# A change to a kernel

A Trainium2 kernel in raw Bass. Each change is traced through the code before it is run; then its result is given, and at the end why.

## The inputs

From the reference program:

~~~python
kernel_name = 'mk_flamingo_gated_d1_seqx_r4_2958f5'
~~~

The reference program's inputs, by name, type and shape:

~~~text
x: float32 [16, 256, 256]
ctx_1024: float32 [16, 256, 256]
g_xattn: float32 [1]
g_ffn: float32 [1]
L0_xattn_igate_w: float32 [8, 768]
L0_xattn_igate_b: float32 [8]
L0_xattn_fgate_w: float32 [8, 768]
L0_xattn_fgate_b: float32 [8]
L0_xattn_ln_scale: float32 [256]
L0_ffn_gate_w: float32 [256, 8]
L0_ffn_ew1: float32 [8, 256, 512]
L0_ffn_ew2: float32 [8, 256, 512]
L0_ffn_ew3: float32 [8, 512, 256]
L0_ffn_sw1: float32 [256, 512]
L0_ffn_sw2: float32 [256, 512]
L0_ffn_sw3: float32 [512, 256]
~~~

## The kernel

This version passes the check below. Parts that the changes do not touch are left out, as marked.

~~~python
from contextlib import ExitStack
import concourse.bass as bass
from concourse import mybir
F32 = mybir.dt.float32
F16 = mybir.dt.float16
BF16 = mybir.dt.bfloat16
I32 = mybir.dt.int32
U32 = mybir.dt.uint32
ALU = mybir.AluOpType
ACT = mybir.ActivationFunctionType
AX = mybir.AxisListType
P = 128
LN_EPS = 1e-5
DEN_EPS = 1e-6
MASKED = -1e30
def at(n, count=1):
    return bass.ds(n, count)
def wait_from(eng, sem, value):
    if isinstance(value, int) and value <= 0:
        return
    eng.wait_ge(sem, value)
class Steps:
    def __init__(self, eng, sem, base=0):
        self.eng, self.sem, self.base, self.n = eng, sem, base, 0
    def then(self, instruction):
        instruction.then_inc(self.sem, 1)
        self.n += 1
        self.eng.wait_ge(self.sem, self.base + self.n)
def stepped(eng, unroll, total, step):
    for u in range(unroll):
        step(u, u, 0)
    with eng.Fori(1, total // unroll) as i:
        for u in range(unroll):
            step(unroll * i + u, u, i)
def looped(eng, unroll, first, end, step):
    with eng.Fori(0, (end - first) // unroll) as i:
        for u in range(unroll):
            step(unroll * i + (first + u), (first + u) % unroll, i + (first + u) // unroll)
def flamingo_block(nc, x, ctx_in, g_xattn, g_ffn, igate_w, igate_b, fgate_w, fgate_b, ln_scale,
                   gate_w, ew1, ew2, ew3, sw1, sw2, sw3, out):
# ... lines 41 to 46 stand in the diff
    TT = B * TPB
    C = D // P
    HPC = NH // C
    BH = B * NH
    assert BH == P and DH == 32 and HID == 4 * P and TPB == 2
    QK_SCALE = DH ** -0.5
    KH = HID // P
    PIECE = C * HID
    PIECES = 3 * (E + 1)
    TOP = 2
    NT = (TOP * TT * P + E * (P - 1)) // P
    ROW = 2 * D + 32
    es = ExitStack()
    with es:
        def sb(name, shape, dt, stack=es):
            return stack.enter_context(nc.sbuf_tensor(name, shape, dt))
        def sem(name):
            return es.enter_context(nc.semaphore(name))
# ... lines 65 to 67 left out
        qk = nc.dram_tensor("qk_split", [B, 2, 2, NH, DH, S], F16, kind="Internal").ap()
        slots = nc.dram_tensor("slots", [NT * P, ROW // 2], U32, kind="Internal").ap()
        am = nc.dram_tensor("gate_parts", [3, 2, BH, S], BF16, kind="Internal").ap()
        ident = sb("ident", [P, P], F32)
        ident_h = sb("ident_h", [P, P], F16)
# ... lines 73 to 75 left out
        xs = sb("xs", [P, TT, D], F32)
        half = sb("half", [P, TT], F32)
        small = sb("small", [P, 8, TT], F32)
        mean = sb("mean", [P, TT], F32)
        rstd = sb("rstd", [P, TT], F32)
        stats = sb("stats", [P, TT, 6], F32)
        gains = sb("gains", [P, 2], F32)
        gains_in = sb("gains_in", [P, 2], F32)
        ps = es.enter_context(nc.psum_tensor("ps", [P, 8, 512], F32))
        early = ExitStack()
        with early:
# ... lines 87 to 93 stand in the diff
            gw_tmp = sb("gw_tmp", [P, C, 2 * NH], F32, early)
            c_raw = sb("c_raw", [P, 4, TPB, D], F32, early)
            qn = sb("qn", [P, 2, TPB, D], F32, early)
            split = sb("split", [P, 2, 2, 2, C, S], F16, early)
            g_tok = sb("g_tok", [P, TPB, 2, BH], F32, early)
            bias = sb("bias", [P, 2], F32, early)
            ones = sb("ones", [P, S], F32, early)
            zf = sb("zf", [P, S], F32, early)
            zt = sb("zt", [P, S], F32, early)
            lf = sb("lf", [P, S], F32, early)
            cs = sb("cs", [P, S], F32, early)
            am32 = sb("am32", [P, 2, S], F32, early)
            am_r = sb("am_r", [P, 2, S], F32, early)
            am_p = sb("am_p", [P, 3, 2, S], BF16, early)
            nd = sb("nd", [P, S], F32, early)
            en_h = sb("en_h", [P, S], F32, early)
            en = sb("en", [P, TPB, BH], F32, early)
            ks = sb("ks", [3 * DH, 2, NH, S], F16, early)
            qs = sb("qs", [3 * DH, 2, NH, S], F16, early)
            a_rows = sb("a_rows", [6, 2, NH, S], BF16, early)
# ... lines 114 to 120 stand in the diff
        xr = xr_w[:].bitcast(F16)
        stage = sb("stage", [P, 2, PIECE], F32)
        xt = sb("xt", [P, 2, 2 * D], F16)
        slot_i = sb("slot_i", [P, TOP, TT], U32)
        tile_e = sb("tile_e", [P, NT], I32)
        routing = ExitStack()
        with routing:
            xn = sb("xn", [P, 2, D], F32, routing)
            rg = sb("rg", [P, C, E], F32, routing)
            rg16 = sb("rg16", [P, 2, C, E], F16, routing)
# ... lines 131 to 148 left out
        rows = rows_w[:].bitcast(F16)
        act_g = sb("act_g", [P, 2, HID], F32)
        hid = sb("hid", [P, 2, HID], F32)
        hid_t = sb("hid_t", [P, 2, 2, HID], F16)
        y = sb("y", [P, 2, D], F32)
        meta = xr_w[:, :, D:ROW // 2].bitcast(F32)
        gates_ps = ps[:, 4, :].rearrange("p (t g n) -> p t g n", t=TPB, g=2)
        x_in = [sem(f"x_in{u}") for u in range(4)]
        c_in = [sem(f"c_in{u}") for u in range(4)]
        gw_in, vec_in = sem("gw_in"), sem("vec_in")
        consts, pool_step, half_set = sem("consts"), sem("pool_step"), sem("half_set")
        gw_tr, gw_ready = sem("gw_tr"), sem("gw_ready")
        var_ready, rstd_ready = sem("var_ready"), sem("rstd_ready")
        qn_ready, q_tr, k_tr, hi_ready, lo_ready = (sem(n) for n in ("qn_ready", "q_tr", "k_tr", "hi_ready", "lo_ready"))
        split_out = [sem(f"split_out{u}") for u in range(2)]
        gates_done, v_ready = sem("gates_done"), sem("v_ready")
        g_copied, g_tr, exp_ready, ln_ready, nabs_ready = (sem(n) for n in ("g_copied", "g_tr", "exp_ready", "ln_ready", "nabs_ready"))
        nd_ready, en_ready, en_tr, en_tok = (sem(n) for n in ("nd_ready", "en_ready", "en_tr", "en_tok"))
# ... lines 167 to 175 stand in the diff
        xn_ready, xhi_ready, xlo_ready, row_tr, row_copied, logits_done = (
            sem(n) for n in ("xn_ready", "xhi_ready", "xlo_ready", "row_tr", "row_copied", "logits_done"))
        lg_read, gap_ready, gap_exp, hot_ready, ranks_done = (
            sem(n) for n in ("lg_read", "gap_ready", "gap_exp", "hot_ready", "ranks_done"))
        dve_e, routed, meta_set, scattered = sem("dve_e"), sem("routed"), sem("meta_set"), sem("scattered")
        stage_in = [sem(f"stage_in{u}") for u in range(2)]
        rows_in = [sem(f"rows_in{u}") for u in range(4)]
        piece_hi, piece_lo = sem("piece_hi"), sem("piece_lo")
        x_tr, xt_ready, up1, up2, silu, hid_ready, hid_tr, hid_hi, hid_lo, down_done = (
            sem(n) for n in ("x_tr", "xt_ready", "up1", "up2", "silu", "hid_ready", "hid_tr", "hid_hi", "hid_lo",
                             "down_done"))
        y_ready, y_out = sem("y_ready"), [sem(f"y_out{u}") for u in range(2)]
        ye_ready, add_turn, added = sem("ye_ready"), sem("add_turn"), sem("added")
        block = es.enter_context(nc.Block())
        @block.sync
        def _(sp):
            def load_x(b, u, i):
                wait_from(sp, x_in[u], 16 * i)
                sp.dma_start(xs[:, at(TPB * b, TPB)], x_v[:, at(TPB * b, TPB)]).then_inc(x_in[u], 16)
            def load_ctx(b, u, i):
                wait_from(sp, k_tr, b - 3)
                wait_from(sp, v_ready, b - 3)
                sp.dma_start(c_raw[:, u], c_v[:, at(TPB * b, TPB)]).then_inc(c_in[u], 16)
            stepped(sp, 4, B, load_x)
            stepped(sp, 4, B, load_ctx)
            sp.wait_ge(am_out, 16)
# ... lines 202 to 208 stand in the diff
                                     qk[at(b), which, part].rearrange("o h d s -> d (o h) s")).then_inc(heads_in[u], 16)
                sp.dma_start(m_rows[0:3, u], am[:, 0, at(NH * b, NH), :]).then_inc(heads_in[u], 16)
                sp.dma_start(a_rows[3:6, u], am[:, 1, at(NH * b, NH), :]).then_inc(heads_in[u], 16)
            stepped(sp, 2, B, load_heads)
            def load_piece(src, slot):
                sp.dma_start(stage[:, slot], src).then_inc(stage_in[slot], 16)
            def expert_piece(e, m):
# ... lines 216 to 222 stand in the diff
            for k in (3, 4):
                sp.wait_ge(piece_lo, k - 1)
                load_piece(expert_piece(0, k - 3), k % 2)
            def store_shared(n, p):
                sp.wait_ge(y_ready, n + 1)
                sp.dma_start(out_v[:, at(n)], y[:, p:p + 1]).then_inc(y_out[p], 16)
            def shared_turn(n, u, e, m):
                store_shared(n - 1, (u - 1) % 2)
                sp.wait_ge(piece_lo, n + 3)
                load_piece(expert_piece(e, m), u % 2)
            with sp.Fori(0, 3) as i:
# ... lines 234 to 239 left out
            sp.wait_ge(scattered, 16 * TOP * TT)
            def load_rows(k, u, i):
                wait_from(sp, added, 16 * (k - 3))
                sp.dma_start(rows_w[:, u], slots[at(P * k, P), :]).then_inc(rows_in[u], 16)
# ... lines 244 to 247 left out
            looped(sp, 4, 4, NT - 3, load_rows)
            for k in range(NT - 3, NT):
                load_rows(k, k % 4, k // 4)
            sp.wait_ge(added, 16 * NT)
        @block.gpsimd
        def _(pool):
            order = Steps(pool, pool_step)
            pool.dma_start(gw_rows[0:NH, :], igate_w).then_inc(gw_in, 16)
            pool.dma_start(gw_rows[NH:2 * NH, :], fgate_w).then_inc(gw_in, 16)
            pool.dma_start(gains_in[:, 0:1], g_xattn.unsqueeze(0).partition_broadcast(P)).then_inc(vec_in, 16)
            pool.dma_start(gains_in[:, 1:2], g_ffn.unsqueeze(0).partition_broadcast(P)).then_inc(vec_in, 16)
            pool.dma_start(ln_gain[:], ln_scale.unsqueeze(0).partition_broadcast(P)).then_inc(vec_in, 16)
            for b in range(B):
                pool.dma_start(bias[NH * b:NH * (b + 1), 0:1], igate_b.unsqueeze(1)).then_inc(vec_in, 16)
                pool.dma_start(bias[NH * b:NH * (b + 1), 1:2], fgate_b.unsqueeze(1)).then_inc(vec_in, 16)
# ... lines 263 to 270 left out
            nc.gpsimd.tensor_copy(ident_b[:], ident[:]).then_inc(consts, 1)
            order.then(nc.gpsimd.memset(earlier[:], 1.0))
            order.then(nc.gpsimd.affine_select(out=earlier[:], in_=earlier[:], compare_op=ALU.is_ge, fill=0.0,
                                               base=-1, pattern=[[1, P]], channel_multiplier=-1))
            nc.gpsimd.memset(ones_b[:], 1.0)
            order.then(nc.gpsimd.memset(pad_row[:], 0))
            nc.gpsimd.iota(pad_row[:, D + E:D + E + 1].bitcast(I32), pattern=[[0, 1]], base=TT * P,
                           channel_multiplier=1).then_inc(pad_set, 1)
            pool.wait_ge(pad_set, 1)
            pool.dma_start(slots.rearrange("(t p) r -> p t r", p=P),
                           pad_row[:].unsqueeze(1).broadcast_to([P, NT, ROW // 2])).then_inc(pad_out, 16)
            pool.dma_start(out[TT * P:TT * P + P, :], pad_row[:, 0:D].bitcast(F32)).then_inc(pad_out, 16)
            nc.gpsimd.memset(half[:], -0.5).then_inc(half_set, 1)
# ... lines 284 to 304 stand in the diff
                order.then(nc.gpsimd.iota(count_i[:, 0:columns], pattern=pattern, base=base, channel_multiplier=0))
                order.then(nc.gpsimd.tensor_copy(dst, count_i[:, 0:columns]))
            number(rev[:], E, [[-1, E]], E)
            number(thresh[:], TT, [[P, TT]], 0)
            number(count_f[:], NT, [[1, NT]], 0)
            nc.gpsimd.memset(ones_t[:], 1.0).then_inc(numbers, 1)
            reciprocal_root(3)
            order.then(nc.gpsimd.memset(meta, 0.0))
            nc.gpsimd.iota(xr_w[:, :, D + E:D + E + 1].bitcast(I32), pattern=[[P, TT], [0, 1]], base=0,
                           channel_multiplier=1).then_inc(meta_set, 1)
# ... lines 315 to 324 left out
            def add_rows(k, u, i):
# ... lines 326 to 328 left out
                nc.gpsimd.indirect_dma_start(
                    out=out, out_offset=bass.IndirectOffsetOnAxis(
                        ap=rows_w[:, u, D + E:D + E + 1], axis=0),
                    in_=y[:, u % 2], in_offset=None, compute_op=ALU.add).then_inc(added, 16)
# ... lines 333 to 337 left out
        @block.scalar
        def _(act):
            act.wait_ge(vec_in, 16 * (3 + 2 * B))
            nc.scalar.activation(gains[:], gains_in[:], ACT.Tanh).then_inc(tanh_ready, 1)
# ... lines 342 to 345 left out
            def high(b, u, i):
# ... lines 347 to 350 left out
                nc.scalar.activation(split[:, p, 0, 0], ps[:, p], ACT.Copy).then_inc(hi_ready, 1)
                act.wait_ge(k_tr, b + 1)
                nc.scalar.activation(split[:, p, 1, 0], ps[:, 2 + p], ACT.Copy).then_inc(hi_ready, 1)
                if not isinstance(b, int) or b > 0:
                    store_split(b - 1, 1 - p)
            stepped(act, 4, B, high)
            store_split(B - 1, (B - 1) % 2)
            act.wait_ge(nabs_ready, 1)
            nc.scalar.activation(zt[:], zt[:], ACT.Exp).then_inc(exp_ready, 1)
            act.wait_ge(exp_ready, 1)
# ... lines 361 to 374 stand in the diff
                                     ACT.Copy).then_inc(piece_hi, 1)
            for k in range(3):
                piece_high(k, k % 2, k // 2)
            def copy_rows(n, p):
                act.wait_ge(row_tr, n + 1)
                wait_from(act, logits_done, n - 1)
                nc.scalar.activation(xt[:, p], ps[:, p, 0:D].bitcast(F16), ACT.Copy).then_inc(row_copied, 1)
            def row_high(n, p, i):
                act.wait_ge(xn_ready, n + 1)
                nc.scalar.activation(xr[:, at(n), 0:D].rearrange("p o d -> p (o d)"), xn[:, p], ACT.Copy).then_inc(xhi_ready, 1)
                if not isinstance(n, int) or n > 0:
                    copy_rows(n - 1, 1 - p)
            stepped(act, 2, TT, row_high)
            copy_rows(TT - 1, (TT - 1) % 2)
            act.wait_ge(gap_ready, 1)
            nc.scalar.activation(top[:, 4], top[:, 3], ACT.Exp).then_inc(gap_exp, 1)
            def copy_x(n, p):
                act.wait_ge(x_tr, n + 1)
                wait_from(act, up2, n - 1)
                nc.scalar.activation(xt[:, p], ps[:, 7, 0:D].bitcast(F16), ACT.Copy).then_inc(xt_ready, 1)
            def gate_silu(n, p):
                act.wait_ge(up1, n + 1)
                wait_from(act, hid_ready, n - 1)
                nc.scalar.activation(act_g[:, p], ps[:, p], ACT.Silu).then_inc(silu, 1)
            def hid_high(n, p):
                act.wait_ge(hid_tr, n + 1)
                wait_from(act, down_done, n - 1)
                nc.scalar.activation(hid_t[:, p, 0], ps[:, 4], ACT.Copy).then_inc(hid_hi, 1)
            def expert_y(k, u, i):
# ... lines 404 to 406 left out
                if isinstance(k, int) and k < 2:
                    act.wait_ge(y_out[k], 16 * (TT // 2))
                wait_from(act, added, 16 * (k - 1))
                nc.scalar.activation(y[:, u % 2], ps[:, 5, 0:D], ACT.Copy,
                                     scale=rows_w[:, u, D:D + E].bitcast(F32)[:, at(e)]).then_inc(ye_ready, 1)
# ... lines 412 to 438 left out
        def _(dve):
# ... lines 440 to 446 left out
            nc.vector.tensor_tensor(gw[:, :, 1], gw_sum[:], gw[:, :, 0], ALU.subtract).then_inc(gw_ready, 1)
            def layer_stats(n):
# ... lines 449 to 452 left out
                nc.vector.tensor_scalar(mean[:], small[:, 0], 0.5, None, ALU.mult)
                order.then(nc.vector.scalar_tensor_tensor(small[:, 3], small[:, 1], 0.25, small[:, 1], ALU.mult, ALU.mult))
                order.then(nc.vector.scalar_tensor_tensor(small[:, 4], small[:, 2], 1.0 / D, small[:, 3], ALU.mult, ALU.add))
                nc.vector.tensor_scalar(small[:, 6], small[:, 4], LN_EPS, None, ALU.add).then_inc(var_ready, 1)
                dve.wait_ge(rstd_ready, n)
            def x_stats(b, u, i):
                dve.wait_ge(x_in[u], 16 * i + 16)
                for t in range(TPB):
                    nc.vector.bn_stats(stats[:, at(TPB * b + t)], xs[:, at(TPB * b + t)])
            stepped(dve, 4, B, x_stats)
            order.then(nc.vector.memset(small[:, 7], 0.0))
            layer_stats(1)
            def queries(b, u, i):
                p = u % 2
                wait_from(dve, q_tr, b - 1)
                for t in range(TPB):
                    n = TPB * b + t
                    last = nc.vector.tensor_scalar(qn[:, p, t], xs[:, at(n)].rearrange("p o d -> p (o d)"),
                                                   mean[:, at(n)], rstd[:, at(n)], ALU.subtract, ALU.mult)
                last.then_inc(qn_ready, 1)
            def low(b, u, i):
                p = u % 2
                for w in range(2):
                    dve.wait_ge(hi_ready, 2 * b + w + 1)
                    nc.vector.tensor_tensor(split[:, p, w, 1].rearrange("p c s -> p (c s)"), ps[:, 2 * w + p],
                                            split[:, p, w, 0].rearrange("p c s -> p (c s)"),
                                            ALU.subtract).then_inc(lo_ready, 1)
# ... lines 480 to 482 left out
            stepped(dve, 4, B, queries_and_low)
            dve.wait_ge(gates_done, B)
            nc.vector.tensor_copy(g_tok[:].rearrange("p t g n -> p (t g n)"), ps[:, 4]).then_inc(g_copied, 1)
            dve.wait_ge(g_tr, 1)
            dve.wait_ge(vec_in, 16 * (3 + 2 * B))
            ig, fg = ps[:, 5, 0:S], ps[:, 5, S:2 * S]
            order.then(nc.vector.tensor_scalar(zf[:], fg, bias[:, 1:2], None, ALU.add))
            order.then(nc.vector.scalar_tensor_tensor(zt[:], zf[:], -1.0, zf[:], ALU.mult, ALU.min))
            nc.vector.tensor_scalar(zf[:], zf[:], 0.0, None, ALU.min).then_inc(nabs_ready, 1)
            dve.wait_ge(ln_ready, 1)
            order.then(nc.vector.tensor_tensor(lf[:], zf[:], zt[:], ALU.subtract))
            order.then(nc.vector.tensor_tensor_scan(cs[:], ones[:], lf[:], 0.0, ALU.mult, ALU.add))
            order.then(nc.vector.scalar_tensor_tensor(am32[:, 1], ig, bias[:, 0:1], cs[:], ALU.add, ALU.subtract))
            order.then(nc.vector.tensor_tensor_scan(lf[:], am32[:, 1], am32[:, 1], -3e38, ALU.max, ALU.max))
            nc.vector.tensor_tensor(nd[:], cs[:], lf[:], ALU.add).then_inc(nd_ready, 1)
            order.then(nc.vector.tensor_scalar(am32[:, 0], lf[:], -1.0, None, ALU.mult))
            order.then(nc.vector.tensor_copy(am_p[:, 0], am32[:]))
            order.then(nc.vector.tensor_tensor(am_r[:], am32[:], am_p[:, 0], ALU.subtract))
            order.then(nc.vector.tensor_copy(am_p[:, 1], am_r[:]))
# ... lines 502 to 547 stand in the diff
            nc.vector.tensor_tensor(rg16[:, 1], rg[:], rg16[:, 0], ALU.subtract).then_inc(rg_ready, 1)
            def piece_low(k, slot):
                dve.wait_ge(piece_hi, k + 1)
                nc.vector.tensor_tensor(w16[:, at(k), 1].rearrange("p o n -> p (o n)"), stage[:, slot],
                                        w16[:, at(k), 0].rearrange("p o n -> p (o n)"), ALU.subtract).then_inc(piece_lo, 1)
            for k in range(3):
                piece_low(k, k % 2)
            def row_low(n, p):
                dve.wait_ge(xhi_ready, n + 1)
                nc.vector.tensor_tensor(xr[:, at(n), D:2 * D].rearrange("p o d -> p (o d)"), xn[:, p],
                                        xr[:, at(n), 0:D].rearrange("p o d -> p (o d)"), ALU.subtract).then_inc(xlo_ready, 1)
            def normalise(n, p, i):
                wait_from(dve, xlo_ready, n - 1)
                nc.vector.tensor_scalar(xn[:, p], xs[:, at(n)].rearrange("p o d -> p (o d)"), mean[:, at(n)],
                                        rstd[:, at(n)], ALU.subtract, ALU.mult).then_inc(xn_ready, 1)
                if not isinstance(n, int) or n > 0:
                    row_low(n - 1, 1 - p)
            stepped(dve, 2, TT, normalise)
# ... lines 566 to 568 left out
            by_tile = lambda a: a.unsqueeze(2).broadcast_to([P, TT, E])
            by_expert = lambda a: a.unsqueeze(1).broadcast_to([P, TT, E])
            nc.vector.tensor_copy(lg[:].rearrange("p t e -> p (t e)"), ps[:, 6, 0:TT * E]).then_inc(lg_read, 1)
            dve.wait_ge(lg_read, 1)
            def pick(k, values, best):
                order.then(nc.vector.tensor_reduce(top[:, best], values[:], AX.X, ALU.max))
                order.then(nc.vector.tensor_tensor(tmp[:], values[:], by_tile(top[:, best]), ALU.is_equal))
                order.then(nc.vector.tensor_tensor(tmp[:], tmp[:], by_expert(rev[:]), ALU.mult))
# ... lines 577 to 579 left out
            order.then(nc.vector.scalar_tensor_tensor(lg[:], hot[:, 0], -3e38, lg[:], ALU.mult, ALU.add))
            pick(1, lg, 1)
            nc.vector.tensor_tensor(hot_b[:], hot[:, 0], hot[:, 1], ALU.add).then_inc(hot_ready, 1)
            nc.vector.tensor_tensor(top[:, 3], top[:, 1], top[:, 0], ALU.subtract).then_inc(gap_ready, 1)
            dve.wait_ge(gap_exp, 1)
            order.then(nc.vector.tensor_scalar(top[:, 5], top[:, 4], 1.0, None, ALU.add))
            order.then(nc.vector.reciprocal(top[:, 6], top[:, 5]))
            order.then(nc.vector.tensor_scalar(top[:, 6], top[:, 6], gains[:, 1:2], None, ALU.mult))
            order.then(nc.vector.tensor_tensor(top[:, 7], top[:, 4], top[:, 6], ALU.mult))
            order.then(nc.vector.tensor_tensor(tmp[:], hot[:, 0], by_tile(top[:, 6]), ALU.mult))
            order.then(nc.vector.tensor_tensor(pos[:], hot[:, 1], by_tile(top[:, 7]), ALU.mult))
            dve.wait_ge(meta_set, 1)
            nc.vector.tensor_tensor(meta[:, :, 0:E], tmp[:], pos[:], ALU.add).then_inc(meta_set, 1)
            dve.wait_ge(ranks_done, 1)
            before = ps[:, 6, 0:TT * E].rearrange("p (t e) -> p t e", e=E)
            totals = ps[:, 6, TT * E:2 * TT * E].rearrange("p (t e) -> p t e", e=E)
            for e in range(E):
                last = nc.vector.tensor_tensor_scan(cum[:, :, e], ones_t[:], totals[:, :, e], 0.0, ALU.mult, ALU.add)
# ... lines 598 to 616 left out
            def hid_product(n, p):
# ... lines 618 to 620 left out
                nc.vector.tensor_tensor(hid[:, p], act_g[:, p], ps[:, 2 + p], ALU.mult).then_inc(hid_ready, 1)
            def hid_low(n, p):
                dve.wait_ge(hid_hi, n + 1)
                nc.vector.tensor_tensor(hid_t[:, p, 1], ps[:, 4], hid_t[:, p, 0], ALU.subtract).then_inc(hid_lo, 1)
            def shared_y(n, p, half):
                dve.wait_ge(down_done, n + 1)
                wait_from(dve, y_out[p], 16 * half)
                nc.vector.scalar_tensor_tensor(y[:, p], ps[:, 5, 0:D], gains[:, 1:2],
                                               xs[:, at(n)].rearrange("p o d -> p (o d)"),
                                               ALU.mult, ALU.add).then_inc(y_ready, 1)
# ... lines 631 to 653 left out
        @block.tensor
        def _(pe):
            pe.wait_ge(consts, 1)
            pe.wait_ge(gw_in, 32)
            for k in range(6):
                last = nc.tensor.transpose(ps[:, 5, 2 * NH * k:2 * NH * (k + 1)], gw_rows[:, P * k:P * (k + 1)],
                                           ident[0:2 * NH, 0:2 * NH])
            last.then_inc(gw_tr, 1)
            pe.wait_ge(gw_ready, 1)
            def gate_products(b, p):
                pe.wait_ge(lo_ready, 2 * b + 2)
                for t in range(TPB):
                    terms = [(w, l, c, g) for w in range(2) for c in range(C) for l, g in ((0, 0), (0, 1), (1, 0))]
                    for k, (w, l, c, g) in enumerate(terms):
                        last = nc.tensor.matmul(gates_ps[:, t, :, at(NH * b, NH)], split[:, p, w, l, c, P * t:P * (t + 1)],
                                                gw[:, w, g, c, :].rearrange("p (g h) -> p g h", g=2),
                                                start=k == 0, stop=k == len(terms) - 1)
                last.then_inc(gates_done, 1)
            def turn(b, u, i):
                p = u % 2
                wait_from(pe, lo_ready, 2 * b - 2)
                for done, src, bank in ((q_tr, qn[:, p], p), (k_tr, c_raw[:, u], 2 + p)):
                    if bank < 2:
# ... lines 677 to 679 left out
                    for t in range(TPB):
                        for c in range(C):
                            last = nc.tensor.transpose(ps[:, bank, S * c + P * t:S * c + P * (t + 1)],
                                                       src[:, t, P * c:P * (c + 1)], ident[:])
                    last.then_inc(done, 1)
                if not isinstance(b, int) or b > 0:
                    gate_products(b - 1, 1 - p)
            stepped(pe, 4, B, turn)
            gate_products(B - 1, (B - 1) % 2)
            pe.wait_ge(g_copied, 1)
            for g in range(2):
                for t in range(TPB):
                    last = nc.tensor.transpose(ps[:, 5, S * g + P * t:S * g + P * (t + 1)], g_tok[:, t, g, :], ident[:])
            last.then_inc(g_tr, 1)
            pe.wait_ge(en_ready, 1)
            for t in range(TPB):
                last = nc.tensor.transpose(ps[:, 6, P * t:P * (t + 1)], en_h[:, P * t:P * (t + 1)], ident[:])
            last.then_inc(en_tr, 1)
            pe.wait_ge(consts, 2)
            pe.wait_ge(v_ready, B)
# ... lines 700 to 707 stand in the diff
                    bank = ps[:, 2 * q + j]
                    nc.tensor.matmul(bank[:, 0:S], a_rows[:, u, h, 0:P], m_rows[:, u, h, :], start=True, stop=False,
                                     skip_group_check=True)
                    nc.tensor.matmul(bank[:, S:S + P], a_rows[:, u, h, P:S], m_rows[:, u, h, P:S], start=False,
                                     stop=False, skip_group_check=True)
                    for k in (0, 2):
                        last = nc.tensor.matmul(bank[:, P * k:P * (k + 1)], ident_b[:], causal[:], start=False,
                                                stop=True, skip_group_check=True)
# ... lines 716 to 750 stand in the diff
                view = ps[:, bank, 0:D].bitcast(F16)
                for k in range(2 * C):
                    last = nc.tensor.transpose(view[:, P * k:P * (k + 1)], src[:, P * k:P * (k + 1)], ident_h[:])
                return last
            def logits(n, p):
                pe.wait_ge(row_copied, n + 1)
                terms = [(c, a, g) for c in range(C) for a, g in SPLIT]
                for k, (c, a, g) in enumerate(terms):
                    last = nc.tensor.matmul(ps[:, 6, at(E * n, E)], xt[:, p, D * a + P * c:D * a + P * (c + 1)],
                                            rg16[:, g, c, :], start=k == 0, stop=k == len(terms) - 1)
                last.then_inc(logits_done, 1)
            def row_turn(n, p, i):
                pe.wait_ge(xlo_ready, n + 1)
                wait_from(pe, row_copied, n - 1)
                transpose_rows(p, xr[:, at(n), 0:2 * D].rearrange("p o d -> p (o d)")).then_inc(row_tr, 1)
                if not isinstance(n, int) or n > 0:
                    logits(n - 1, 1 - p)
            stepped(pe, 2, TT, row_turn)
# ... lines 769 to 771 left out
            nc.tensor.matmul(ps[:, 6, 0:TT * E], earlier[:], hot_b[:].rearrange("p t e -> p (t e)"), start=True, stop=True)
            nc.tensor.matmul(ps[:, 6, TT * E:2 * TT * E], ones_b[:], hot_b[:].rearrange("p t e -> p (t e)"), start=True,
# ... lines 774 to 777 left out
            def turn_own(n):
                turn_x(n, xr[:, at(n), 0:2 * D].rearrange("p o d -> p (o d)"))
            def turn_slots(k, u, i):
                pe.wait_ge(rows_in[u], 16 * i + 16)
                turn_x(TT + k, rows[:, u, 0:2 * D])
            def up(n, p, piece):
                pe.wait_ge(xt_ready, n + 1)
                wait_from(pe, hid_ready, n - 1)
                for m, done in ((0, up1), (1, up2)):
                    terms = [(c, a, g) for c in range(C) for a, g in SPLIT]
                    for k, (c, a, g) in enumerate(terms):
                        w = w16[:, at(piece + m), g, HID * c:HID * (c + 1)].rearrange("p o n -> p (o n)")
                        last = nc.tensor.matmul(ps[:, 2 * m + p], xt[:, p, D * a + P * c:D * a + P * (c + 1)], w,
                                                start=k == 0, stop=k == len(terms) - 1)
                    last.then_inc(done, 1)
            def down(n, p, piece):
                pe.wait_ge(hid_lo, n + 1)
                terms = [(c, a, g) for c in range(KH) for a, g in SPLIT]
                for k, (c, a, g) in enumerate(terms):
                    w = w16[:, at(piece + 2), g, D * c:D * (c + 1)].rearrange("p o n -> p (o n)")
                    last = nc.tensor.matmul(ps[:, 5, 0:D], hid_t[:, p, a, P * c:P * (c + 1)], w,
                                            start=k == 0, stop=k == len(terms) - 1)
                last.then_inc(down_done, 1)
            def turn_hid(n, p):
                pe.wait_ge(hid_ready, n + 1)
                wait_from(pe, hid_lo, n)
                for c in range(KH):
                    last = nc.tensor.transpose(ps[:, 4, P * c:P * (c + 1)], hid[:, p, P * c:P * (c + 1)], ident[:])
                last.then_inc(hid_tr, 1)
# ... lines 807 to 828 left out
            def expert_step(k, u, i):
                first, last = (isinstance(k, int) and k == n for n in (0, NT - 1))
# ... lines 831 to 874 left out
~~~

## The check

Each version is built for the chip and then run in the instruction-level simulator with its race detector on. The run must end, and the outputs must be finite and agree with the reference within bounds. A version can fail by a data race, a semaphore race, a deadlock, NaN or inf, wrong values, a read of memory that it has not written, or a refusal by the build. The simulator fills memory that was never written with NaN and refuses most reads of bytes that still belong to an earlier tile. The race detector takes semaphore waits and drains, with what follows from them, as order. Queue order serves between TensorE's matmuls and transposes, except in the row-tile case below; on another engine it does not order a compute instruction's write after an earlier compute instruction's read, whatever the distance. It also counts as data races, when nothing orders them, two engines on one PSUM bank and 32-partition quadrant, reads included; two matmuls from different row tiles of one tiling mode into one bank and quadrant; and two Pool instructions in which different Q7 cores both read or both write the same 16 partitions, the cores being counted from each operand's start partition. A wait on an engine's compute instruction covers its earlier compute instructions. Most reads of SBUF or PSUM bytes last written under another tensor's name are refused, padding included.

## Change 1, to the kernel above

~~~diff
--- before.py
+++ after.py
@@ -41,6 +41,7 @@
     B, S, D = x.shape
     NH = igate_w.shape[0]
     DH = D // NH
+    VW = DH + 2
     E = gate_w.shape[1]
     HID = ew1.shape[2]
     TPB = S // P
@@ -87,7 +88,7 @@
             ln_gain = sb("ln_gain", [P, D], F32, early)
             ident_b = sb("ident_b", [P, P], BF16, early)
             causal = sb("causal", [P, P], BF16, early)
-            v_ext = sb("v_ext", [P, TT, NH, DH + 1], F32, early)
+            v_ext = sb("v_ext", [P, 2, TT, NH, VW], F16, early)
             gw_rows = sb("gw_rows", [2 * NH, 3 * D], F32, early)
             gw_sum = sb("gw_sum", [P, 2, C, 2 * NH], F32, early)
             gw = sb("gw", [P, 2, 2, C, 2 * NH], F16, early)
@@ -114,7 +115,9 @@
             m_rows = sb("m_rows", [6, 2, NH, S], BF16, early)
             decay = sb("decay", [P, 2, 2, 3 * P], F32, early)
             cmat = sb("cmat", [P, 2, 2, 3 * P], F32, early)
-            den = sb("den", [P, 2, TPB, NH], F32, early)
+            c16 = sb("c16", [P, NH // 2, 2, 2, 3 * P], F16, early)
+            den = sb("den", [P, 2, TPB, NH // 2], F32, early)
+            offset = sb("offset", [P, TT], F32, early)
             hbuf = sb("hbuf", [P, TT, D], F32, early)
         w16 = sb("w16", [P, PIECES, 2, PIECE], F16)
         xr_w = sb("xr", [P, TT, ROW // 2], U32)
@@ -167,9 +170,11 @@
         am_ready, am_out = sem("am_ready"), sem("am_out")
         dve_a, dve_b, dve_c, dve_d = (sem(f"dve_{n}") for n in "abcd")
         heads_in = [sem(f"heads_in{u}") for u in range(2)]
-        arg_ready, s_ready, decay_ready, c_ready, h_ready, h_read = (
-            sem(n) for n in ("arg_ready", "s_ready", "decay_ready", "c_ready", "h_ready", "h_read"))
-        h_stats = sem("h_stats")
+        arg_ready, s_ready, decay_ready, c_ready, c_hi, c_lo, h_ready, h_read = (
+            sem(n) for n in ("arg_ready", "s_ready", "decay_ready", "c_ready", "c_hi", "c_lo", "h_ready", "h_read"))
+        gain_set = sem("gain_set")
+        h_stats, v_hi, offset_ready, h_norm, h_gained = (
+            sem(n) for n in ("h_stats", "v_hi", "offset_ready", "h_norm", "h_gained"))
         tanh_ready = sem("tanh_ready")
         pad_set, pad_out = sem("pad_set"), sem("pad_out")
         rg_in, rg_ready, numbers, floats = sem("rg_in"), sem("rg_ready"), sem("numbers"), sem("floats")
@@ -202,7 +207,7 @@
             sp.wait_ge(split_out[0], 16 * (B // 2))
             sp.wait_ge(split_out[1], 16 * (B // 2))
             def load_heads(b, u, i):
-                wait_from(sp, h_ready, NH // 2 * (b - 1))
+                wait_from(sp, s_ready, NH * (b - 1))
                 for dst, which, parts in ((qs, 0, (0, 1, 0)), (ks, 1, (0, 0, 1))):
                     for r, part in enumerate(parts):
                         sp.dma_start(dst[DH * r:DH * (r + 1), u],
@@ -216,7 +221,7 @@
                 w, chunks = ((ew1, C), (ew2, C), (ew3, KH))[m]
                 return w[at(e)].rearrange("e (c p) n -> p (e c) n", c=chunks)
             sp.wait_ge(h_ready, NH // 2 * B)
-            sp.wait_ge(dve_d, 3 * TT)
+            sp.wait_ge(dve_d, 2 * B)
             for k, w in enumerate((sw1, sw2, sw3)):
                 wait_from(sp, piece_lo, k - 1)
                 load_piece(w.rearrange("(c p) n -> p c n", p=P), k % 2)
@@ -284,21 +289,38 @@
             pool.wait_ge(half_set, 1)
             nc.gpsimd.memset(a_rows[:], 1.0)
             nc.gpsimd.memset(m_rows[:], 1.0)
-            nc.gpsimd.memset(v_ext[:, :, :, DH:DH + 1], 1.0).then_inc(consts, 1)
+            nc.gpsimd.memset(v_ext[:, 0, :, :, DH:VW], 1.0)
+            nc.gpsimd.memset(v_ext[:, 1, :, :, DH:VW], 0.0).then_inc(consts, 1)
             def reciprocal_root(n):
                 pool.wait_ge(var_ready, n)
                 nc.gpsimd.tensor_tensor(rstd[:], small[:, 6], half[:], ALU.pow).then_inc(rstd_ready, 1)
             reciprocal_root(1)
             def values(b, u, i):
                 pool.wait_ge(c_in[u], 16 * i + 16)
-                nc.gpsimd.tensor_copy(v_ext[:, at(TPB * b, TPB), :, 0:DH],
-                                      c_raw[:, u].rearrange("p t (h d) -> p t h d", h=NH)).then_inc(v_ready, 1)
+                v = c_raw[:, u].rearrange("p t (h d) -> p t h d", h=NH)
+                v_high, v_low = (v_ext[:, k, at(TPB * b, TPB), :, 0:DH] for k in range(2))
+                nc.gpsimd.tensor_copy(v_high, v).then_inc(v_hi, 1)
+                pool.wait_ge(v_hi, b + 1)
+                nc.gpsimd.tensor_tensor(v_low, v, v_high, ALU.subtract).then_inc(v_ready, 1)
             stepped(pool, 4, B, values)
             pool.wait_ge(am_ready, 1)
             pool.dma_start(am.rearrange("a k n s -> n a k s"), am_p[:]).then_inc(am_out, 16)
+            def mixed_low(b, u, i):
+                for pair in range(NH // 2):
+                    pool.wait_ge(c_hi, NH // 2 * b + pair + 1)
+                    nc.gpsimd.tensor_tensor(c16[:, pair, 1], cmat[:, pair % 2], c16[:, pair, 0],
+                                            ALU.subtract).then_inc(c_lo, 1)
+            stepped(pool, 2, B, mixed_low)
             reciprocal_root(2)
+            def gain(b, u, i):
+                h_b = hbuf[:, at(TPB * b, TPB)]
+                pool.wait_ge(h_norm, b + 1)
+                nc.gpsimd.tensor_tensor(h_b, h_b, ln_gain[:].unsqueeze(1).broadcast_to([P, TPB, D]),
+                                        ALU.mult).then_inc(h_gained, 1)
+            pool.wait_ge(gain_set, 1)
+            stepped(pool, 2, B, gain)
             pool.wait_ge(h_ready, NH // 2 * B)
-            pool.wait_ge(dve_d, 3 * TT)
+            pool.wait_ge(dve_d, 2 * B)
             for c in range(C):
                 pool.dma_start(rg[:, c], gate_w[P * c:P * (c + 1), :]).then_inc(rg_in, 16)
             def number(dst, columns, pattern, base):
@@ -361,14 +383,30 @@
             nc.scalar.activation(zt[:], zt[:], ACT.Ln, bias=1.0).then_inc(ln_ready, 1)
             act.wait_ge(nd_ready, 1)
             nc.scalar.activation(en_h[:], nd[:], ACT.Exp, scale=-1.0).then_inc(en_ready, 1)
-            def decays(b, u, i):
+            def decays(n, q):
+                act.wait_ge(arg_ready, n + 1)
+                wait_from(act, c_ready, 2 * (n - 1))
+                nc.scalar.activation(decay[:, q], ps[:, 2 * q:2 * q + 2, 0:3 * P], ACT.Exp).then_inc(decay_ready, 1)
+            def mixed_high(n, pair):
+                act.wait_ge(c_ready, 2 * n + 2)
+                wait_from(act, h_ready, n - 3)
+                nc.scalar.activation(c16[:, pair, 0], cmat[:, pair % 2], ACT.Copy).then_inc(c_hi, 1)
+            def decays_and_high(b, u, i):
                 for pair in range(NH // 2):
                     n = NH // 2 * b + pair
-                    q = pair % 2
-                    act.wait_ge(arg_ready, n + 1)
-                    wait_from(act, c_ready, n - 1)
-                    nc.scalar.activation(decay[:, q], ps[:, 2 * q:2 * q + 2, 0:3 * P], ACT.Exp).then_inc(decay_ready, 1)
-            stepped(act, 2, B, decays)
+                    decays(n, pair % 2)
+                    if pair or not isinstance(b, int) or b > 0:
+                        mixed_high(n - 1, (pair - 1) % (NH // 2))
+            stepped(act, 2, B, decays_and_high)
+            mixed_high(NH // 2 * B - 1, NH // 2 - 1)
+            act.wait_ge(offset_ready, 1)
+            def normal(b, u, i):
+                for t in range(TPB):
+                    h_n = hbuf[:, at(TPB * b + t)].rearrange("p o d -> p (o d)")
+                    last = nc.scalar.activation(h_n, h_n, ACT.Identity, bias=offset[:, at(TPB * b + t)],
+                                                scale=rstd[:, at(TPB * b + t)])
+                last.then_inc(h_norm, 1)
+            stepped(act, 2, B, normal)
             def piece_high(k, slot, turn):
                 act.wait_ge(stage_in[slot], 16 * turn + 16)
                 nc.scalar.activation(w16[:, at(k), 0].rearrange("p o n -> p (o n)"), stage[:, slot],
@@ -502,46 +540,69 @@
             order.then(nc.vector.tensor_tensor(am32[:], am_r[:], am_p[:, 1], ALU.subtract))
             nc.vector.tensor_copy(am_p[:, 2], am32[:]).then_inc(am_ready, 1)
             dve.wait_ge(en_tr, 1)
-            nc.vector.tensor_copy(en[:].rearrange("p t n -> p (t n)"), ps[:, 6, 0:S]).then_inc(en_tok, 1)
+            nc.vector.tensor_scalar(en[:].rearrange("p t n -> p (t n)"), ps[:, 6, 0:S], DEN_EPS, None,
+                                    ALU.add).then_inc(en_tok, 1)
             dve.wait_ge(en_tok, 1)
-            def mix(b, u, i):
-                chain = Steps(dve, dve_c, 4 * b)
-                for pair in range(NH // 2):
-                    n = NH // 2 * b + pair
-                    q = pair % 2
-                    dve.wait_ge(decay_ready, n + 1)
-                    dve.wait_ge(s_ready, n + 1)
-                    wait_from(dve, h_ready, n - 1)
-                    nc.vector.scalar_tensor_tensor(cmat[:, q], ps[:, 4:6, 0:3 * P], QK_SCALE, decay[:, q],
+            def mix(n, q):
+                dve.wait_ge(decay_ready, n + 1)
+                wait_from(dve, c_lo, n - 1)
+                for j in range(2):
+                    dve.wait_ge(s_ready, 2 * n + j + 1)
+                    nc.vector.scalar_tensor_tensor(cmat[:, q, j], ps[:, 4 + j, 0:3 * P], QK_SCALE, decay[:, q, j],
                                                    ALU.mult, ALU.mult).then_inc(c_ready, 1)
-                dve.wait_ge(h_ready, NH // 2 * (b + 1))
-                h_ps = ps[:, 6:8, 0:NH * (DH + 1)].rearrange("p t (h e) -> p t h e", h=NH)
-                chain.then(nc.vector.scalar_tensor_tensor(den[:, 0], h_ps[:, :, :, DH], -1.0, en[:, :, at(NH * b, NH)],
-                                                          ALU.mult, ALU.max))
-                chain.then(nc.vector.tensor_tensor(den[:, 1], h_ps[:, :, :, DH], den[:, 0], ALU.max))
-                chain.then(nc.vector.tensor_scalar(den[:, 1], den[:, 1], DEN_EPS, None, ALU.add))
-                chain.then(nc.vector.reciprocal(den[:, 0], den[:, 1]))
-                nc.vector.tensor_tensor(hbuf[:, at(TPB * b, TPB)].rearrange("p t (h d) -> p t h d", h=NH),
-                                        h_ps[:, :, :, 0:DH],
-                                        den[:, 0].unsqueeze(3).broadcast_to([P, TPB, NH, DH]),
+            def divide(b, side):
+                m = 2 * b + side
+                chain = Steps(dve, dve_c, 4 * m)
+                dve.wait_ge(h_ready, 2 * (m + 1))
+                h_ps = ps[:, 6 + side, 0:TPB * (NH // 2) * (DH + 1)].rearrange("p (t h e) -> p t h e", t=TPB, h=NH // 2)
+                h_sb = hbuf[:, at(TPB * b, TPB)].rearrange("p t (h d) -> p t h d", h=NH)
+                heads = slice(NH // 2 * side, NH // 2 * (side + 1))
+                chain.then(nc.vector.tensor_copy(den[:, 0], h_ps[:, :, :, DH]))
+                chain.then(nc.vector.scalar_tensor_tensor(den[:, 1], den[:, 0], -1.0, den[:, 0], ALU.mult, ALU.max))
+                chain.then(nc.vector.scalar_tensor_tensor(
+                    den[:, 0], den[:, 1], DEN_EPS, en[:, :, at(NH * b + NH // 2 * side, NH // 2)], ALU.add, ALU.max))
+                chain.then(nc.vector.reciprocal(den[:, 1], den[:, 0]))
+                nc.vector.tensor_tensor(h_sb[:, :, heads], h_ps[:, :, :, 0:DH],
+                                        den[:, 1].unsqueeze(3).broadcast_to([P, TPB, NH // 2, DH]),
                                         ALU.mult).then_inc(h_read, 1)
-                dve.wait_ge(h_read, b + 1)
+            def head_stats(b):
+                dve.wait_ge(h_read, 2 * b + 2)
                 for t in range(TPB):
                     last = nc.vector.bn_stats(stats[:, at(TPB * b + t)], hbuf[:, at(TPB * b + t)])
                 last.then_inc(h_stats, 1)
-            stepped(dve, 2, B, mix)
+            def mix_and_divide(b, u, i):
+                later = not isinstance(b, int) or b > 0
+                for pair in range(NH // 2):
+                    mix(NH // 2 * b + pair, pair % 2)
+                    if later and pair % 2 == 0:
+                        divide(b - 1, pair // 2)
+                    if later and pair == NH // 2 - 1:
+                        head_stats(b - 1)
+            stepped(dve, 2, B, mix_and_divide)
+            for side in range(2):
+                divide(B - 1, side)
+            head_stats(B - 1)
             dve.wait_ge(h_stats, B)
+            dve.wait_ge(tanh_ready, 1)
+            nc.vector.tensor_scalar(ln_gain[:], ln_gain[:], gains[:, 0:1], None, ALU.mult).then_inc(gain_set, 1)
             layer_stats(2)
-            dve.wait_ge(tanh_ready, 1)
-            order.then(nc.vector.tensor_scalar(ln_gain[:], ln_gain[:], gains[:, 0:1], None, ALU.mult))
-            def residual(n, u, i):
-                chain = Steps(dve, dve_d, 3 * n)
-                h_n = hbuf[:, at(n)].rearrange("p o d -> p (o d)")
-                x_n = xs[:, at(n)].rearrange("p o d -> p (o d)")
-                chain.then(nc.vector.scalar_tensor_tensor(h_n, h_n, mean[:, at(n)], ln_gain[:], ALU.subtract, ALU.mult))
-                chain.then(nc.vector.scalar_tensor_tensor(x_n, h_n, rstd[:, at(n)], x_n, ALU.mult, ALU.add))
-                chain.then(nc.vector.bn_stats(stats[:, at(n)], x_n))
-            stepped(dve, 2, TT, residual)
+            nc.vector.scalar_tensor_tensor(offset[:], mean[:], -1.0, rstd[:], ALU.mult, ALU.mult).then_inc(offset_ready, 1)
+            def residual(b):
+                x_b = xs[:, at(TPB * b, TPB)]
+                dve.wait_ge(h_gained, b + 1)
+                nc.vector.tensor_tensor(x_b, x_b, hbuf[:, at(TPB * b, TPB)], ALU.add).then_inc(dve_d, 1)
+            def x1_stats(b):
+                dve.wait_ge(dve_d, b + 1)
+                for t in range(TPB):
+                    last = nc.vector.bn_stats(stats[:, at(TPB * b + t)], xs[:, at(TPB * b + t)])
+                last.then_inc(h_stats, 1)
+            def residual_and_stats(b, u, i):
+                residual(b)
+                if not isinstance(b, int) or b > 0:
+                    x1_stats(b - 1)
+            stepped(dve, 2, B, residual_and_stats)
+            x1_stats(B - 1)
+            dve.wait_ge(h_stats, 2 * B)
             layer_stats(3)
             dve.wait_ge(rg_in, 16 * C)
             order.then(nc.vector.tensor_copy(rg16[:, 0], rg[:]))
@@ -700,8 +761,10 @@
             pe.wait_ge(lo_ready, 2 * B)
             pe.wait_ge(am_ready, 1)
             pe.wait_ge(en_tok, 1)
-            def exponents(b, u, pair):
+            def exponents(b, u, turn, pair):
                 n, q = NH // 2 * b + pair, pair % 2
+                if pair == 0:
+                    pe.wait_ge(heads_in[u], 8 * 16 * (turn + 1))
                 wait_from(pe, decay_ready, n - 1)
                 for j in range(2):
                     h = 2 * pair + j
@@ -716,35 +779,48 @@
                 last.then_inc(arg_ready, 1)
             def scores(b, u, pair):
                 n = NH // 2 * b + pair
-                wait_from(pe, c_ready, n)
                 for j in range(2):
                     h = 2 * pair + j
+                    wait_from(pe, c_ready, 2 * n - 1 + j)
                     nc.tensor.matmul(ps[:, 4 + j, 0:S], ks[:, u, h, 0:P], qs[:, u, h, :], start=True, stop=True)
-                    last = nc.tensor.matmul(ps[:, 4 + j, S:S + P], ks[:, u, h, P:S], qs[:, u, h, P:S], start=True, stop=True)
-                last.then_inc(s_ready, 1)
-            def heads(b, u, pair):
-                n, q = NH // 2 * b + pair, pair % 2
-                pe.wait_ge(c_ready, n + 1)
-                if pair == 0:
-                    wait_from(pe, h_read, b)
+                    nc.tensor.matmul(ps[:, 4 + j, S:S + P], ks[:, u, h, P:S], qs[:, u, h, P:S], start=True,
+                                     stop=True).then_inc(s_ready, 1)
+            def heads(b, pair):
+                n, side = NH // 2 * b + pair, pair // 2
+                pe.wait_ge(c_lo, n + 1)
+                if pair % 2 == 0:
+                    wait_from(pe, h_read, 2 * b + side - 1)
+                bank = ps[:, 6 + side, 0:TPB * (NH // 2) * (DH + 1)].rearrange("p (t h e) -> p t h e", t=TPB, h=NH // 2)
                 for j in range(2):
                     h = 2 * pair + j
-                    cols = slice((DH + 1) * h, (DH + 1) * (h + 1))
-                    v0, v1 = (v_ext[:, at(TPB * b + t), h, :].rearrange("p o e -> p (o e)") for t in range(TPB))
-                    nc.tensor.matmul(ps[:, 6, cols], cmat[:, q, j, 0:P], v0, start=True, stop=True)
-                    nc.tensor.matmul(ps[:, 7, cols], cmat[:, q, j, P:S], v0, start=True, stop=False)
-                    last = nc.tensor.matmul(ps[:, 7, cols], cmat[:, q, j, S:S + P], v1, start=False, stop=True)
+                    for t, blocks in ((0, ((0, 0),)), (1, ((1, 0), (2, 1)))):
+                        terms = [(block, kt, a, g) for block, kt in blocks for a, g in ((0, 0), (0, 1), (1, 0))]
+                        for k, (block, kt, a, g) in enumerate(terms):
+                            last = nc.tensor.matmul(
+                                bank[:, t, h % (NH // 2), :], c16[:, pair, a, j, P * block:P * (block + 1)],
+                                v_ext[:, g, at(TPB * b + kt), h, 0:DH + 1].rearrange("p o e -> p (o e)"),
+                                start=k == 0, stop=k == len(terms) - 1)
                 last.then_inc(h_ready, 1)
-            def attend(b, u, i):
-                pe.wait_ge(heads_in[u], 8 * 16 * (i + 1))
-                exponents(b, u, 0)
-                scores(b, u, 0)
+            def attend(b, u, i, first=False, last=False):
                 for pair in range(NH // 2):
-                    if pair + 1 < NH // 2:
-                        exponents(b, u, pair + 1)
-                        scores(b, u, pair + 1)
-                    heads(b, u, pair)
-            stepped(pe, 2, B, attend)
+                    ahead = (b, u, i, pair + 1) if pair < NH // 2 - 1 else None if last else (b + 1, 1 - u, i + u, 0)
+                    if ahead:
+                        exponents(*ahead)
+                    if pair >= 2 or not first:
+                        heads(b if pair >= 2 else b - 1, (pair - 2) % (NH // 2))
+                    if ahead:
+                        scores(ahead[0], ahead[1], ahead[3])
+            exponents(0, 0, 0, 0)
+            scores(0, 0, 0)
+            attend(0, 0, 0, first=True)
+            attend(1, 1, 0)
+            with pe.Fori(1, B // 2 - 1) as i:
+                for u in range(2):
+                    attend(2 * i + u, u, i)
+            attend(B - 2, 0, B // 2 - 1)
+            attend(B - 1, 1, B // 2 - 1, last=True)
+            for pair in (2, 3):
+                heads(B - 1, pair)
             pe.wait_ge(rg_ready, 1)
             SPLIT = ((0, 0), (0, 1), (1, 0))
             def transpose_rows(bank, src):
~~~

### Trace

1. Hunks, in the diff's order.
   - `VW = DH + 2`.
   - `v_ext` becomes F16 with high and low parts.
   - `c16` and `offset` are added, and `den` is halved.
   - New semaphores: `c_hi`, `c_lo`, `gain_set`, `v_hi`, `offset_ready`, `h_norm`, `h_gained`.
   - SP: `load_heads` waits on `s_ready`, and the stage gate becomes `dve_d, 2 * B`.
   - Pool: padding memsets, split `values`, `mixed_low`, `gain`, and a gate on `dve_d, 2 * B`.
   - Scalar: `decays`, `mixed_high`, `normal`.
   - Vector: DEN_EPS folded into `en`; new `mix`, `divide`, `head_stats`, `residual`, `x1_stats`.
   - Tensor: `exponents` takes the `heads_in` wait, `scores` increments per head, `heads` uses banks 6 and 7 by side, and `attend` is skewed.

2. Sizes. Six transposes of 128 columns cover 3D, so D=256. Then NH=8, B=16, TT=32, S=256, and there are four pairs per b. `v_ext` goes from 32·8·33·4=33792 to 2·32·8·34·2=34816 bytes. `c16` adds 4·2·2·384·2=12288 and `offset` adds 128. The printed early tensors sum to about 156000 bytes and the printed persistent ones to about 36000, near 192000 against roughly 212992. Space is not close to the limit.

3. `v_ext`. Does anything read its columns before they are written? Columns 32 and 33 come from the two memsets, the second of which increments `consts`. PE has `pe.wait_ge(consts, 2)`. Columns 0:32 high are written with `v_hi`, and the low part follows `pool.wait_ge(v_hi, b + 1)` and increments `v_ready`. PE waits `v_ready, B`. Heads read 0:DH+1, all written.

4. Does `load_heads` overwrite rows still in use? For b=2 it waits `s_ready, 8`. Scores increment once per head, so 8 means all scores of b=0, and the exponents of b=0 precede them on PE. `m_rows` and `a_rows` are therefore free too. The ahead call gives (b+1, 1-u, i+u): from b=1, u=1, i=0 it is b=2, slot 0, turn 1, wait 256, which is the second load of slot 0. The last, b=15, is slot 1, turn 7, wait 1024, which equals 8·16·8.

5. `decay` and banks 0..3. Exponents n wait `decay_ready, n - 1`, so n-2 has been read. `decays` n waits `c_ready, 2 * (n - 1)`, both heads of n-2. Scores n, head j, wait 2n-1+j, exactly mix n-1 for head j; with n=1 these are 1 and 2. Bank 4+j is thus released before PE rewrites it. For n=0, bank 4 was freed by `g_copied` and bank 5 by `am_ready`.

6. `cmat` and `c16`. Mix n waits `c_lo, n - 1`, so Pool has read n-2, and Pool had waited for `c_hi` of n-2, so Scalar's read is covered as well. `mixed_high` n waits `h_ready, n - 3`, meaning heads 0..n-4 are done with that slot; at n=4 the value is 1. Pool's low write waits on the `c_hi` that follows. Heads n wait `c_lo, n + 1`.

7. Banks 6 and 7. Divide m=2b+side waits `h_ready, 2 * (m + 1)`: b=0 side 0 gives 2, side 1 gives 4, matching pairs 0,1 and 2,3. Heads rewriting the bank wait `h_read, 2 * b + side - 1`: for b=1 side 0 that is 1, side 1 is 2. Width is 2·4·33=264 columns, inside a bank. Each group opens and closes before the next, so clearing of written bits, as the Trainium skill's PSUM page describes it, harms no open group.

8. Can the skewed pipeline stall? PE position n issues exponents n+1, heads n-2, scores n+1. DVE's divide(b-1,0) follows mix 4b and needs heads 4b-3, issued at position 4b-1 before scores 4b. Divide(b-1,1) follows mix 4b+2 and needs heads 4b-1, issued at position 4b+1 before scores 4b+2. Heads 4b, at position 4b+2, need divide(b-1,0), which by then needs only mix 4b. At the end, heads(15,2) and (15,3) give `h_ready`=64 and `divide(B - 1, side)` proceeds. This section drains.

9. `den` chain. Base 4m with four `then` calls agrees. The chain's first wait in the next divide covers the previous product's read of `den[:, 1]`. `head_stats(b)` waits `h_read, 2 * b + 2`, then `h_stats` reaches 16.

10. Normalisation. `gain_set` follows `tanh_ready`; `offset` follows `rstd_ready` through `layer_stats(2)`. Scalar waits `offset_ready`, Pool waits `h_norm, b + 1`, and DVE waits `h_gained, b + 1`. Every read has a producer wait. Scalar and Pool issue 16 increments each, so DVE gets through all 16 residuals.

11. What is the total of `dve_d`? The old `Steps(dve, dve_d, 3 * n)` made 96 and is removed. The new increment is `nc.vector.tensor_tensor(x_b, ...).then_inc(dve_d, 1)` inside `residual(b)`: first trip b=0 gives 1, b=8 gives 9, b=15 gives 16. `x1_stats` waits `dve_d, b + 1` but increments `h_stats`, which ends at 32 and meets `dve.wait_ge(h_stats, 2 * B)`. So `dve_d` stands at 16.

12. Who waits for more? SP has `sp.wait_ge(dve_d, 2 * B)`, which is 32, before the first `load_piece`. Pool has the same 32 before the `gate_w` DMAs that increment `rg_in`. DVE passes `h_stats` 32, enters `layer_stats(3)`, which waits `rstd_ready, 3`. Pool's `reciprocal_root(3)` stands after the `dve_d` wait, so DVE stops there. Scalar stops at `stage_in`, PE at `rg_ready`.

13. Could an unprinted line add 16? The omitted DVE lines before this point include part of `layer_stats`. The old chain's base 3n required `dve_d` to be zero at the first residual, after two `layer_stats` calls, and those lines are unchanged. Increments later on DVE lie behind the `rstd_ready` wait and cannot be reached.

14. Weighing. Attention order, banks and slot reuse close, and no earlier race or unwritten read shows. The count of `dve_d` falls short of the two waits on every schedule: 16 against 32, with SP, Pool, DVE, Scalar and PE all held. The forecast is a hang after the last residual.

Verdict before the run: it deadlocks (chance of passing: 3 in 100).

### Result

The version deadlocked.

~~~text
DeadlockException: Deadlock detected!
simulate(): machine quiescent with 11 timeline(s) still parked — deadlock:
  The program has branches, so an instruction said to be still to come may never run.
  Core 0: PL is stuck at I-797 (DMACopy, kernel.py:325): dve_d (Sem140) is 16 and must be >= 32. Everything found on this core that adds to it has run; DVE I-2940 (TensorTensor, kernel.py:593) is the last in program order.
  Core 0: SP is stuck at I-296 (DMACopy, kernel.py:219): dve_d (Sem140) is 16 and must be >= 32. Everything found on this core that adds to it has run; DVE I-2940 (TensorTensor, kernel.py:593) is the last in program order.
  Core 0: DVE is stuck at I-2991 (EventSemaphore, just before kernel.py:608): rstd_ready (Sem116) is 2 and must be >= 3. PL I-813 (TensorTensor, kernel.py:296) would add 1, but comes 9 instructions after I-797, where PL is stuck.
  Core 0: PE is stuck at I-5151 (EventSemaphore, just before kernel.py:829): rg_ready (Sem161) is 0 and must be >= 1. DVE I-2994 (TensorTenso
~~~

## Trying a fix

Step 12 found this deadlock. The message puts SP at I-296 and PL at I-797, both with `dve_d` at 16 of 32; DVE waits for `rstd_ready` 3, held behind PL. A repair must make both thresholds `B`, the number of residual increments.

~~~diff
--- before.py
+++ after.py
@@ -222,5 +222,5 @@
                 return w[at(e)].rearrange("e (c p) n -> p (e c) n", c=chunks)
             sp.wait_ge(h_ready, NH // 2 * B)
-            sp.wait_ge(dve_d, 2 * B)
+            sp.wait_ge(dve_d, B)
             for k, w in enumerate((sw1, sw2, sw3)):
                 wait_from(sp, piece_lo, k - 1)
@@ -321,5 +321,5 @@
             stepped(pool, 2, B, gain)
             pool.wait_ge(h_ready, NH // 2 * B)
-            pool.wait_ge(dve_d, 2 * B)
+            pool.wait_ge(dve_d, B)
             for c in range(C):
                 pool.dma_start(rg[:, c], gate_w[P * c:P * (c + 1), :]).then_inc(rg_in, 16)
~~~

Sixteen residual increments now meet both waits. The last covers every read of `hbuf`, and through `h_gained` and `h_norm` also those of `ln_gain` and `offset`; the later `x1_stats` touches only persistent `xs` and `stats`, so reuse of early space stays ordered. No space is added. The remaining risk is a fault in the phases the hang hid, such as a left-out line or the F16 splits' accuracy, and it looks small. Chance of passing: 90 in 100.

The patched version passed the check.

The pass confirms that the two thresholds were the whole fault and that the phases behind them run; the patched version was not run on a chip. The patch cures the fault and gives up no part of the change. The try says that a repair must make both thresholds `B`, which is too strict: waiting at both gates for `h_stats` to reach `2 * B` would also let them open. It would, however, hold the loads until the last `x1_stats`, which needs none of the reused space. Both hunks ran together, so neither was tested alone.

## Why change 1 failed

The deciding rule is that a wait above the sum of every reachable increment never passes. It follows from the code and is stated by the message. Before the change the two sides agreed: three chained steps per row tile over 32 tiles met the gates' `3 * TT`.

The Trainium skill's page "Debugging Trainium Hangs" lists unsatisfiable semaphore waits as a cause of kernel hangs, so a chip would hang as well (not run).

The trace in hindsight. The forecast was right, and steps 11 and 12 decided it.

Step 2 is false where it says the early tensors "sum to about 156000 bytes" and the total is "near 192000". The printed early tensors make about 168264 bytes and the persistent ones about 35728, together about 203992. That leaves only some 9000 below about 208 KiB, with some declarations left out, so "Space is not close to the limit" is false as well. The version was nevertheless built and run.

Step 13 rested partly on left-out lines of `layer_stats`. The message settles that doubt, since everything found that adds to `dve_d` had run. The first run reached the residual stage, which bears out step 8's claim that the attention section drains. The patched version passed, so the hang hid no second fault that the check can find.

To carry over. When a change alters how many increments a semaphore receives per loop, or moves some of them to another semaphore, recount its final value and compare it with every wait on it in the other engines' programs, including waits that the same diff rewrote.
